# A change to a kernel

A Trainium2 kernel in raw Bass. Each change is traced through the code before it is run; then its result is given, and at the end why.

## The inputs

From the reference program:

~~~python
kernel_name = 'mk_early_fusion_embed_d2_tok_img512_r4_c29094'
~~~

The reference program's inputs, by name, type and shape:

~~~text
x: float32 [32, 3, 224, 224]
x_txt: int32 [32, 77]
L0_tok_conv_w: float32 [768, 128]
L0_tok_conv_b: float32 [128]
L0_tok_cls_token: float32 [1, 1, 128]
L0_tok_pos_embed: float32 [1, 197, 128]
L0_tok_ln1_w: float32 [4, 128]
L0_tok_ln1_b: float32 [4, 128]
L0_tok_qkv_w: float32 [4, 128, 384]
L0_tok_qkv_b: float32 [4, 384]
L0_tok_proj_w: float32 [4, 128, 128]
L0_tok_proj_b: float32 [4, 128]
L0_tok_ln2_w: float32 [4, 128]
L0_tok_ln2_b: float32 [4, 128]
L0_tok_fc1_w: float32 [4, 128, 256]
L0_tok_fc1_b: float32 [4, 256]
L0_tok_fc2_w: float32 [4, 256, 128]
L0_tok_fc2_b: float32 [4, 128]
L0_tok_norm_w: float32 [128]
L0_tok_norm_b: float32 [128]
L0_txt_word2sememe: float32 [8000, 512]
L0_txt_W: float32 [512, 128]
L0_attn_w_qkv: float32 [384, 128]
L0_attn_w_agg: float32 [128, 128]
L0_attn_b_agg: float32 [128]
L0_ffn_ln_in_g: float32 [128]
L0_ffn_ln_in_b: float32 [128]
L0_ffn_router_w: float32 [128, 16]
L0_ffn_router_b: float32 [16]
L0_ffn_ew1: float32 [16, 128, 512]
L0_ffn_eb1: float32 [16, 512]
L0_ffn_ew2: float32 [16, 512, 128]
L0_ffn_eb2: float32 [16, 128]
L0_ffn_sw1: float32 [128, 256]
L0_ffn_sb1: float32 [256]
L0_ffn_sw2: float32 [256, 128]
L0_ffn_sb2: float32 [128]
L0_ffn_ff_ln_g: float32 [128]
L0_ffn_ff_ln_b: float32 [128]
L0_ffn_ff_w1: float32 [128, 512]
L0_ffn_ff_b1: float32 [512]
L0_ffn_ff_w2: float32 [512, 128]
L0_ffn_ff_b2: float32 [128]
L1_attn_W_qkv: float32 [128, 384]
L1_attn_b_qkv: float32 [384]
L1_attn_W_out: float32 [128, 128]
L1_attn_b_out: float32 [128]
L1_attn_W_gate: float32 [128, 128]
L1_attn_b_gate: float32 [128]
L1_attn_pos_bias: float32 [43, 8]
L1_attn_scale_embed: float32 [43, 16]
L1_attn_if_gain: float32 [8]
L1_attn_disp_amp: float32 [8]
L1_ffn_Wg: float32 [128, 8]
L1_ffn_W1: float32 [8, 128, 256]
L1_ffn_b1: float32 [8, 256]
L1_ffn_W2: float32 [8, 256, 128]
L1_ffn_b2: float32 [8, 128]
~~~

## The kernel

This version passes the check below. Parts that the changes do not touch are left out, as marked.

~~~python
import math
from contextlib import ExitStack
import concourse.bass as bass
from concourse import mybir
F32 = mybir.dt.float32
BF16 = mybir.dt.bfloat16
I32 = mybir.dt.int32
ACT = mybir.ActivationFunctionType
ALU = mybir.AluOpType
AX = mybir.AxisListType
P = 128
BATCH = 32
HEADS, HD = 8, 16
SLOT = 32
EPS = 1e-5
LN_LINKS = 13
RSQRT_MAGIC = float(0x5F3759DF)
class Semaphores:
    FIRST = 110
    def __init__(self, nc, ctx):
        self.nc, self.ctx, self.next = nc, ctx, self.FIRST
    def take(self, name):
        self.next += 1
        return self.ctx.enter_context(self.nc.semaphore(name, num=self.next - 1))
    def finish(self):
        self.nc.all_engine_barrier(sems_to_clear=range(self.FIRST, self.next))
class Geometry:
    def __init__(self, tokens):
        self.tokens = tokens
        self.tiles = -(-tokens // P)
        self.start = [t * P for t in range(self.tiles - 1)] + [tokens - P]
        self.own = [0] * (self.tiles - 1) + [P - (tokens - (self.tiles - 1) * P)]
def rsqrt(e, linked, v, y, s):
    linked(e.tensor_scalar(y.bitcast(I32), v.bitcast(I32), -0.5, RSQRT_MAGIC, ALU.mult, ALU.add))
    for _ in range(3):
        linked(e.tensor_tensor(s, y, y, ALU.mult))
        linked(e.scalar_tensor_tensor(s, s, -0.5, v, ALU.mult, ALU.mult))
        linked(e.scalar_tensor_tensor(y, s, 1.5, y, ALU.add, ALU.mult))
def chain(e, sig):
    count = [0]
    def linked(ins):
        count[0] += 1
        ins.then_inc(sig, 1)
        e.wait_ge(sig, count[0])
    return linked, count
def attention_phase(nc, tag, H, tokens, group, layers, w, ident, identb, mask_in):
    geo = Geometry(tokens)
    T, nt = tokens, geo.tiles
    G, rounds = group, BATCH // group
    N = layers * rounds
    mlp = "fc1" in w
    wide = nt * T <= 512
    jobs = [(h, list(range(nt))) for h in range(HEADS)] if wide else \
        [(h, [t]) for h in range(HEADS) for t in range(nt)]
    Jb = len(jobs)
    J = G * Jb
    JW = (nt if wide else 1) * T
    PV_LAG = 3
    SLOTS = 6
    LOADS_BEFORE = ("m", 1, 0) if wide else ("m", 0, 0)
    FIRST_S = 14 if wide else 26
    def order_of(stages, upcoming):
        tick = [[] for _ in range(J + FIRST_S + Jb * G + 40)]
        b_end = J if "B" in stages else 0
        if "A" in stages:
            for g in range(G):
                at = g * (3 if wide else 5)
                tick[at].append(("yT", g, 0))
                tick[at + 1].append(("qk", g, 0))
                tick[at + 2].append(("v", g, 0))
                tick[at + 6].append(("split", g, 0))
                tick[(at if g in (0, G - 1) else at + 4) + 6].append(("stack", g, 0))
                for j in range(g * Jb, (g + 1) * Jb):
                    tick[FIRST_S + j].append(("s", g, j))
                tick[FIRST_S + (g + 1) * Jb + 2].append(("m", g, 0))
        if "B" in stages:
            for j in range(J):
                tick[j].append(("st", j // Jb, j))
                tick[j + PV_LAG].append(("pv", j // Jb, j))
            for g in range(G):
                end = (g + 1) * Jb + PV_LAG
                tick[end - 1].append(("os", g, 0))
                tick[end + 1].append(("o", g, 0))
                tick[end + 4].append(("oT", g, 0))
                tick[end + 6].append(("proj", g, 0))
        if "C" in stages:
            for g in range(G):
# ... lines 88 to 96 stand in the diff
        return order
    needs = {"yT": 1, "qk": 2, "v": 1, "m": 1, "o": 2, "oT": 1, "proj": 1, "y2T": 1, "fc1": 2, "fc2": 1}
    with ExitStack() as ctx:
        sems = Semaphores(nc, ctx)
        def sb(name, shape, dt=F32):
            return ctx.enter_context(nc.sbuf_tensor(f"{tag}_{name}", shape, dt))
        def signal(name):
            return sems.take(f"{tag}_{name}")
        Wqk = sb("Wqk", [P, 2, 2 * P])
        Wv = sb("Wv", [P, 2, P])
        bvm = sb("bvm", [P, 2, nt, P])
        colsA = sb("colsA", [P, 2, 8])
        rowp = sb("rowp", [P, 2, P])
        Wp = sb("Wp", [P, 2, P])
        if mlp:
            W1 = sb("W1", [P, 2, 2 * P])
            W2 = sb("W2", [P, 2, 2, P])
            colsC = sb("colsC", [P, 2, 8])
            rowf = sb("rowf", [P, 2, P])
        mask = sb("mask", [P, nt])
        table = sb("table", [P, 2])
        Z = sb("Z", [P, G, nt, P])
        yT = sb("yT", [P, G, T])
        qk32 = sb("qk32", [P, G, 2, T])
        rest = sb("rest", [P, G, 2, T])
        parts = sb("parts", [P, G, 2, 3, T], BF16)
        Mx = sb("Mx", [P, G, nt, HEADS])
        Mr = sb("Mr", [P, G, nt, HEADS])
        Mp = sb("Mp", [P, G, nt, 3, HEADS], BF16)
        MT = sb("MT", [3 * HEADS, G, T], BF16)
        QS = sb("QS", [P, 2, G, HEADS, T], BF16)
        KS = sb("KS", [P, 2, G, HEADS, T], BF16)
        VA = sb("VA", [P, 2, G, nt, HEADS, SLOT])
        PR = sb("PR", [P, SLOTS, JW])
        OS = sb("OS", [P, 2, T])
        RD = sb("RD", [P, 2, nt, 4])
        ON = sb("ON", [P, G, nt, P])
        OT = sb("OT", [P, G, nt, P])
        if mlp:
# ... lines 136 to 146 stand in the diff
        gready = [signal(f"gready{i}") for i in range(2)]
        gfree = [signal(f"gfree{i}") for i in range(2)]
        z2_ready = signal("z2_ready")
        yT_ready = signal("yT_ready")
        y2T_ready = signal("y2T_ready")
        qk_ready = signal("qk_ready")
        split1 = signal("split1")
        split2 = signal("split2")
        split3 = signal("split3")
        parts_ready = signal("parts_ready")
        spilled = [signal(f"spilled{g}") for g in range(G)]
        stacked = [signal(f"stacked{g}") for g in range(G)]
        v_ready = signal("v_ready")
        sready = [signal(f"sready{i}") for i in range(4)]
        sfree = [signal(f"sfree{i}") for i in range(4)]
        mp_ready = signal("mp_ready")
        mT_ready = signal("mT_ready")
        m_stacked = signal("m_stacked")
        p_ready = signal("p_ready")
        pv_done = signal("pv_done")
        os_ready = signal("os_ready")
        o_turned = signal("o_turned")
        on_ready = signal("on_ready")
        oT_ready = signal("oT_ready")
        h_biased = signal("h_biased")
        h_attn = signal("h_attn")
        h2_biased = signal("h2_biased")
        h_done = signal("h_done")
        hid_ready = signal("hid_ready")
        fc2_done = signal("fc2_done")
        own = signal("own")
        weights_in = signal("weights_in")
        numbers = range(gready[0].num, weights_in.num + 1)
        ready = sems.take(f"{tag}_ready")
        def group_of(r):
            return H[:, bass.ds(r * G, G), :, :]
        def weight_loads(to, stages, layers_of):
            def one(name, stage):
                return w[name][bass.ds(layers_of[stage], 1)]
            loads = []
            if "A" in stages:
                loads += [(Wqk[:, to, :], one("qkv", "A")[:, :, 0:2 * P].rearrange("o a b -> (o a) b")),
                          (Wv[:, to, :], one("qkv", "A")[:, :, 2 * P:3 * P].rearrange("o a b -> (o a) b")),
                          (bvm[:, to, :, :], one("bvm", "A").rearrange("o p t c -> (o p) t c")),
                          (colsA[:, to, :], one("cols", "A").rearrange("o a b -> (o a) b")),
                          (rowp[:, to, :], one("rows", "A")[:, 0, :].to_broadcast([P, P]))]
            if "B" in stages:
                loads += [(Wp[:, to, :], one("proj", "B").rearrange("o a b -> (o a) b"))]
            if "C" in stages:
                loads += [(W1[:, to, :], one("fc1", "C").rearrange("o a b -> (o a) b")),
                          (W2[:, to, :, :], one("fc2", "C").rearrange("o (c a) b -> (o a) c b", a=P)),
                          (colsC[:, to, :], one("cols", "C").rearrange("o a b -> (o a) b")),
                          (rowf[:, to, :], one("rows", "C")[:, 1, :].to_broadcast([P, P]))]
            return loads
        with nc.Block() as block:
            @block.vector
            def _(e):
                e.memset(KS[96:128, :, :, :, :], -1.0)
                e.memset(VA[:, :, :, :, :, :], 0.0)
                e.memset(table[:, :], 0.0)
            @block.sync
            def _(e):
                e.dma_start(mask[:, :], mask_in).then_inc(ready, 16)
                e.wait_ge(ready, 16)
        with nc.Block() as block:
            @block.vector
            def _(e):
                for b in range(2):
                    for t in range(nt):
                        e.tensor_copy(VA[:, b, :, t, :, HD],
                                      mask[:, t:t + 1].unsqueeze(2).to_broadcast([P, G, HEADS]))
        def one_round(block, stages, q, groups, upcoming, next_group, layers_of):
            order = order_of(stages, upcoming)
            use, uses = {}, 0
            for ev, g, _ in order:
                for i in range(needs.get(ev, 0)):
                    use[ev, g, i] = (uses % 2, uses // 2)
                    uses += 1
            qb = 1 - q
            scores = [x for x in order if x[0] in ("s", "st")]
            suse = {(ev, j): (u % 4, u // 4) for u, (ev, g, j) in enumerate(scores)}
            @block.sync
            def _(e):
                loads = weight_loads(1 - q, upcoming, layers_of)
                loads_at = order.index(LOADS_BEFORE if "A" in stages else order[0])
# ... lines 232 to 250 left out
                if "A" in stages:
# ... lines 252 to 264 left out
            def _(e):
                for ev, g, j in order:
                    if ev in ("yT", "y2T"):
                        z = Z[:, g, :, :]
                        if ev == "y2T":
                            z = Z2[:, g, :, :]
                            e.wait_ge(z2_ready, g + 1)
# ... lines 272 to 372 left out
                                         bank[:, t * P + o:(t + 1) * P], ACT.Identity,
                                         scale=cols[:, wcol:wcol + 1], bias=cols[:, bcol:bcol + 1])
                    a.then_inc(ready, 1)
                    e.wait_ge(ready, g + 1)
                    e.sem_inc(free, 1)
                for ev, g, j in order:
                    if ev == "yT":
                        turned(g, ev, yT[:, g, :], colsA[:, q, :], 2, 3, yT_ready)
                    if ev == "y2T":
                        turned(g, ev, y2T[:, g, :], colsC[:, q, :], 4, 5, y2T_ready)
                    if ev == "qk":
                        for x in range(2):
                            bank, free = filled(e, (ev, g, x))
                            e.activation(qk32[:, g, x, :], bank[:, 0:T], ACT.Identity,
                                         bias=colsA[:, q, x:x + 1]).then_inc(free, 1)
                        e.wait_ge(gfree[use[ev, g, 1][0]], use[ev, g, 1][1] + 1)
                        e.sem_inc(qk_ready, 1)
                    if ev == "st":
                        if j >= SLOTS:
                            e.wait_ge(pv_done, j - SLOTS + 1)
                        b, k = suse[ev, j]
                        e.wait_ge(sready[b], k + 1)
                        e.activation(PR[:, j % SLOTS, :], SB[b][:, 0:JW], ACT.Exp, scale=HD ** -0.5)\
                            .then_inc(sfree[b], 1)
                        e.wait_ge(sfree[b], k + 1)
                        e.sem_inc(p_ready, 1)
                    if ev == "os":
                        e.wait_ge(pv_done, (g + 1) * Jb)
                        if g > 0:
                            e.wait_ge(o_turned, g)
                        for x in range(2):
                            a = e.activation(OS[:, x, :], OB[x][:, 0:T], ACT.Identity)
                        a.then_inc(os_ready, 1)
                    if ev == "oT":
                        bank, free = filled(e, (ev, g, 0))
                        e.activation(OT[:, g, :, :].rearrange("p t c -> p (t c)"), bank[:, 0:nt * P],
                                     ACT.Identity).then_inc(oT_ready, 1)
                        e.wait_ge(oT_ready, g + 1)
                        e.sem_inc(free, 1)
                    if ev == "fc1":
                        if g > 1:
                            b, k = use["fc2", g - 2, 0]
                            e.wait_ge(gready[b], k + 1)
                        for x in range(2):
                            bank, free = filled(e, (ev, g, x))
                            e.activation(hid[:, g % 2, x, :], bank[:, 0:T], ACT.Gelu,
                                         bias=colsC[:, q, 6 + x:7 + x]).then_inc(free, 1)
                        e.wait_ge(gfree[use[ev, g, 1][0]], use[ev, g, 1][1] + 1)
                        e.sem_inc(hid_ready, 1)
                        if g == G - 1:
                            e.activation(table[:, 1:2], table[:, 0:1], ACT.Exp)
            @block.gpsimd
            def _(e):
                if "A" in stages:
                    hA = group_of(groups["A"])
                if "C" in stages:
                    hC = group_of(groups["C"])
                for ev, g, j in order:
                    if ev == "qk":
                        e.wait_ge(qk_ready, g + 1)
                        for x in range(2):
                            e.tensor_copy(parts[:, g, x, 2 * x, :], qk32[:, g, x, :]).then_inc(split1, 1)
                        for x in range(2):
                            e.wait_ge(split1, 2 * g + 1 + x)
                            e.tensor_tensor(rest[:, g, x, :], qk32[:, g, x, :], parts[:, g, x, 2 * x, :],
                                            ALU.subtract).then_inc(split2, 1)
                        e.wait_ge(split2, 2 * g + 2)
                        e.tensor_copy(parts[:, g, :, 1, :], rest[:, g, :, :]).then_inc(split3, 1)
                    if ev == "split":
                        e.tensor_tensor(hA[:, g, :, :], hA[:, g, :, :],
                                        rowp[:, q:q + 1, :].to_broadcast([P, nt, P]), ALU.add)\
                            .then_inc(h_biased, 1)
                    if ev == "y2T":
                        e.wait_ge(z2_ready, g + 1)
                        e.tensor_tensor(hC[:, g, :, :], hC[:, g, :, :],
                                        rowf[:, q:q + 1, :].to_broadcast([P, nt, P]), ALU.add)\
                            .then_inc(h2_biased, 1)
                if "A" in stages:
                    e.wait_ge(h_biased, G)
            @block.vector
# ... lines 453 to 485 stand in the diff
                            e.tensor_tensor(parts[:, g, x, 2 - 2 * x, :], rest[:, g, x, :], parts[:, g, x, 1, :],
                                            ALU.subtract).then_inc(parts_ready, 1)
                    if ev == "v":
                        bank, free = filled(e, (ev, g, 0))
                        for t in range(nt):
                            ins = e.scalar_tensor_tensor(
                                VA[:, q, g, t, :, 0:HD],
                                bank[:, t * P:(t + 1) * P].rearrange("p (h d) -> p h d", d=HD),
                                mask[:, t:t + 1], bvm[:, q, t, :].rearrange("p (h d) -> p h d", d=HD),
                                ALU.mult, ALU.add)
                        ins.then_inc(free, 1)
                    if ev == "s":
                        h, ts = jobs[j % Jb]
                        b, k = suse[ev, j]
                        e.wait_ge(sready[b], k + 1)
                        e.tensor_reduce(Mx[:, g, ts[0]:ts[-1] + 1, h],
                                        SB[b][:, 0:JW].rearrange("p (t k) -> p t k", k=T),
                                        AX.X, ALU.max).then_inc(sfree[b], 1)
                        if j % Jb == Jb - 1:
                            e.wait_ge(sfree[b], k + 1)
                            linked(e.tensor_copy(Mp[:, g, :, 0, :], Mx[:, g, :, :]))
                            linked(e.tensor_tensor(Mr[:, g, :, :], Mx[:, g, :, :], Mp[:, g, :, 0, :], ALU.subtract))
                            linked(e.tensor_copy(Mp[:, g, :, 1, :], Mr[:, g, :, :]))
                            e.tensor_tensor(Mp[:, g, :, 2, :], Mr[:, g, :, :], Mp[:, g, :, 1, :],
                                            ALU.subtract).then_inc(mp_ready, 1)
                    if ev == "m":
                        bank, free = filled(e, (ev, g, 0))
                        bb = bank[:, :].bitcast(BF16)
                        for t in range(nt):
                            o = geo.own[t]
                            ins = e.tensor_copy(MT[:, g, geo.start[t] + o:geo.start[t] + P],
                                                bb[0:3 * HEADS, t * P + o:(t + 1) * P])
                        ins.then_inc(mT_ready, 1)
                        e.wait_ge(mT_ready, g + 1)
                        e.sem_inc(free, 1)
                    if ev == "o":
                        for x in range(2):
                            bank, free = filled(e, (ev, g, x))
                            o4 = bank[:, 0:nt * P].rearrange("p (t h s) -> p t h s", t=nt, s=SLOT)
                            linked(e.reciprocal(RD[:, x, :, :], o4[:, :, :, HD]))
                            e.tensor_tensor(
                                ON[:, g, :, x * 64:(x + 1) * 64].rearrange("p t (h d) -> p t h d", d=HD),
                                o4[:, :, :, 0:HD], RD[:, x, :, :].unsqueeze(3).to_broadcast([P, nt, 4, HD]),
                                ALU.mult).then_inc(free, 1)
                        b, k = use[ev, g, 1]
                        e.wait_ge(gfree[b], k + 1)
                        e.sem_inc(on_ready, 1)
                    if ev == "proj":
                        bank, free = filled(e, (ev, g, 0))
                        e.tensor_tensor(hs["B"][:, g, :, :], bank[:, 0:nt * P].rearrange("p (t c) -> p t c", c=P),
                                        hs["B"][:, g, :, :], ALU.add).then_inc(free, 1)
                    if ev == "fc2":
                        e.wait_ge(h2_biased, g + 1)
                        bank, free = filled(e, (ev, g, 0))
                        e.tensor_tensor(hs["C"][:, g, :, :], bank[:, 0:nt * P].rearrange("p (t c) -> p t c", c=P),
                                        hs["C"][:, g, :, :], ALU.add).then_inc(free, 1)
        def in_flight(n):
            return ("A" if 0 <= n < N else "") + ("B" if 0 <= n - 1 < N else "") + ("C" if mlp and 0 <= n - 2 < N else "")
        def round_at(n, stages, q, upcoming):
            groups = {"A": (n + 2) % rounds, "B": (n + 1) % rounds, "C": n % rounds}
            next_group = (n + 3) % rounds
            layers_of = {"A": (n + 3) // rounds % layers, "B": (n + 2) // rounds % layers,
                         "C": (n + 1) // rounds % layers}
            with nc.Block(no_gpsimd_drain=True) as block:
                one_round(block, stages, q, groups, upcoming, next_group, layers_of)
            nc.all_engine_barrier(sems_to_clear=numbers)
        for n in (-1, 0, 1):
            round_at(n - 2, in_flight(n), n % 2, in_flight(n + 1))
        with nc.Fori(0, N // 2 - 1) as i:
            for p in range(2):
                stages = "ABC" if mlp else "AB"
                round_at(i * 2 + p, stages, p, stages)
        for n in (N, N + 1):
            if in_flight(n):
                round_at(n - 2, in_flight(n), n % 2, in_flight(n + 1))
        sems.finish()
def ffn_phase(nc, tag, src, dst, cfg, w, ident):
    E, chunks, act, act_ff = cfg["experts"], cfg["chunks"], cfg["act"], cfg.get("ff_chunks", 0)
    shared = cfg.get("shared", 0)
    inner, ffc = cfg["inner"], cfg.get("ff_chunks", 0)
# ... lines 566 to 569 left out
    GT = 4
# ... lines 571 to 573 left out
    with ExitStack() as ctx:
        sems = Semaphores(nc, ctx)
        def sb(name, shape, dt=F32):
            return ctx.enter_context(nc.sbuf_tensor(f"{tag}_{name}", shape, dt))
# ... lines 578 to 594 left out
        Z = sb("Z", [P, GT, P])
# ... lines 596 to 610 left out
        st6 = sb("st6", [P, GT, 6])
        mv = sb("mv", [P, GT, 2])
        var = sb("var", [P, GT])
        rs = sb("rs", [P, GT])
        tmp = sb("tmp", [P, GT])
# ... lines 616 to 655 left out
        def one_round(block, r, nt, rows):
            N = (nt - 1) * P + rows
            steps = []
            for u in range(len(units)):
                steps.append(("up", u))
                if u:
                    steps.append(("down", u - 1))
            steps.append(("down", len(units) - 1))
# ... lines 664 to 677 left out
            def _(e):
# ... lines 679 to 683 left out
                def turn(count):
                    e.wait_ge(z_ready, count)
                    general()
                    for t in range(nt):
                        mm = e.transpose(GB[:, t * P:t * P + rows], Z[0:rows, t, :], ident[0:rows, 0:rows])
# ... lines 689 to 775 left out
            def _(e):
                if inner:
                    e.wait_ge(z_ready, 1)
                    e.tensor_tensor(out[0:rows, 0:nt, :], x_of(), Y[0:rows, 0:nt, :], ALU.add)\
                        .then_inc(x_ready, 1)
                    e.wait_ge(x_ready, 1)
                    e.tensor_tensor(out[0:rows, 0:nt, :], out[0:rows, 0:nt, :],
                                    FB2[0:rows, :].unsqueeze(1).to_broadcast([rows, nt, P]), ALU.add)\
                        .then_inc(x_ready, 1)
            @block.vector
            def _(e):
                linked, _n = chain(e, own)
                def norm(x, y):
                    for t in range(nt):
                        ins = e.bn_stats(st6[0:rows, t, :], x[:, t, :])
                    linked(ins)
                    for t in range(nt):
                        ins = e.bn_aggr(mv[0:rows, t, :], st6[0:rows, t, :])
                    linked(ins)
                    linked(e.tensor_scalar(var[0:rows, 0:nt], mv[0:rows, 0:nt, 1], EPS, None, ALU.add))
                    rsqrt(e, linked, var[0:rows, 0:nt], rs[0:rows, 0:nt], tmp[0:rows, 0:nt])
                    for t in range(nt):
                        ins = e.tensor_scalar(y[0:rows, t, :], x[:, t, :], mv[0:rows, t, 0:1],
                                              rs[0:rows, t:t + 1], ALU.subtract, ALU.mult)
                    return ins
                if inner:
                    linked(norm(x_of(), Y))
                    norm(Y[0:rows, 0:nt, :], Z).then_inc(z_ready, 1)
                else:
                    norm(x_of(), Z).then_inc(z_ready, 1)
                L, G_, C, PK = (a[0:rows, 0:nt, :] for a in (lg, gate, comb, pick))
                e.wait_ge(gready, 2)
                linked(e.tensor_tensor(L, GB[0:rows, 0:nt * E].rearrange("p (t e) -> p t e", e=E),
                                       RB[0:rows, :].unsqueeze(1).to_broadcast([rows, nt, E]), ALU.add))
# ... lines 810 to 814 left out
                linked(e.tensor_reduce(tot[0:rows, 0:nt], pe_[0:rows, 0:nt, :], AX.X, ALU.add))
# ... lines 816 to 830 left out
                linked(e.tensor_tensor(PK, PK, L, ALU.add))
# ... lines 832 to 838 left out
                for u in range(U):
                    e.wait_ge(y_filled, u + 1)
                    e.wait_ge(y_added, u + 1)
                    for t in range(nt):
                        ins = e.scalar_tensor_tensor(acc[0:rows, t, :], YB[u % 2][0:rows, t * P:(t + 1) * P],
                                                     comb[0:rows, t, u:u + 1], acc[0:rows, t, :],
                                                     ALU.mult, ALU.add)
                    ins.then_inc(y_added, 1)
                e.wait_ge(y_added, U + 1)
                if ffc:
                    norm(acc[0:rows, 0:nt, :], Z).then_inc(z_ready, 1)
                    e.wait_ge(x_ready, 2)
                    linked(e.tensor_tensor(out[0:rows, 0:nt, :], out[0:rows, 0:nt, :], acc[0:rows, 0:nt, :], ALU.add))
                    e.wait_ge(y_filled, U + 1)
                    e.tensor_tensor(out[0:rows, 0:nt, :],
                                    YB[U % 2][0:rows, 0:nt * P].rearrange("p (t c) -> p t c", c=P),
                                    out[0:rows, 0:nt, :], ALU.add).then_inc(out_ready, 1)
                else:
                    e.tensor_tensor(out[0:rows, 0:nt, :], acc[0:rows, 0:nt, :], x_of(), ALU.add)\
# ... lines 858 to 880 left out
def dilated_phase(nc, tag, src, dst, w, ident, group=2):
    T = w["tokens"]
    geo = Geometry(T)
    nt = geo.tiles
# ... lines 885 to 889 left out
    G, rounds = group, BATCH // group
    KO = NO * HEADS
    with ExitStack() as ctx:
        sems = Semaphores(nc, ctx)
        def sb(name, shape, dt=F32):
            return ctx.enter_context(nc.sbuf_tensor(f"{tag}_{name}", shape, dt))
# ... lines 896 to 909 left out
        Z = sb("Z", [P, G, nt, P])
# ... lines 911 to 924 left out
        st6 = sb("st6", [P, G, nt, 6])
        mv = sb("mv", [P, G, nt, 2])
        var = sb("var", [P, G * nt])
        rs = sb("rs", [P, G * nt])
        tmp = sb("tmp", [P, G * nt])
        banks = [ctx.enter_context(nc.psum_tensor(f"{tag}_ps{i}", [P, 512], F32)) for i in range(8)]
        SB, GB, BB, AB = banks[0:3], banks[3:5], banks[5:7], banks[7]
        order = [("ln", g, 0) for g in range(G)]
        order += [(ev, g, 0) for g in range(G) for ev in ("yT", "qkv")]
        for g in range(G):
            for i in range(NO):
                order.append(("sc", g, i))
                if g and i in (4, 14, 20):
                    order.append((("soft", "norm", "AT")[(4, 14, 20).index(i)], g - 1, 0))
            order.append(("strips", g, 0))
        for g in range(G):
            for i in range(NO):
                order.append(("pv", g, i))
                if g == 0 and G > 1 and i in (4, 14, 20):
                    order.append((("soft", "norm", "AT")[(4, 14, 20).index(i)], G - 1, 0))
            order.append(("gated", g, 0))
            order.append(("proj", g, 0))
        needs = {"yT": 1, "qkv": 4, "soft": nt, "AT": NS, "proj": 1}
        use, uses = {}, 0
        for ev, g, _ in order:
# ... lines 950 to 984 left out
        with nc.Block() as block:
# ... lines 986 to 991 left out
            def _(e):
# ... lines 993 to 998 left out
                e.tensor_scalar(se[:, :], se[:, :], 1.0, HD ** -0.5, ALU.add, ALU.mult).then_inc(built, 1)
                e.tensor_tensor(eff[:, :], pb[:, :, 1], pb[:, :, 2], ALU.mult).then_inc(built, 1)
                e.wait_ge(built, 3)
                e.tensor_tensor(eff[:, :], eff[:, :], pb[:, :, 0], ALU.add)
# ... lines 1003 to 1005 left out
        def one_round(block, r):
# ... lines 1007 to 1015 left out
            def _(e):
# ... lines 1017 to 1030 left out
                for ev, g, i in order:
                    if ev == "yT":
                        e.wait_ge(z_ready, g + 1)
                        bank, done = bank_of((ev, g, 0))
                        for t in range(nt):
                            mm = e.transpose(bank[:, t * P:(t + 1) * P], Z[:, g, t, :], ident[:, :])
# ... lines 1037 to 1137 left out
            def _(e):
                for g in range(G):
                    e.wait_ge(z_ready, g + 1)
                    e.tensor_tensor(out[:, g, :, :], xb(g), bo[:, :].unsqueeze(1).to_broadcast([P, nt, P]),
                                    ALU.add).then_inc(x_ready, 1)
            @block.vector
            def _(e):
# ... lines 1145 to 1147 left out
                for ev, g, i in order:
                    if ev == "ln" and g == 0:
                        for x in range(G):
                            for t in range(nt):
                                ins = e.bn_stats(st6[:, x, t, :], xb(x)[:, t, :])
                        linked(ins)
                        for x in range(G):
                            for t in range(nt):
                                ins = e.bn_aggr(mv[:, x, t, :], st6[:, x, t, :])
                        linked(ins)
                        linked(e.tensor_scalar(var[:, :], mv[:, :, :, 1].rearrange("p g t -> p (g t)"),
                                               EPS, None, ALU.add))
                        rsqrt(e, linked, var[:, :], rs[:, :], tmp[:, :])
                        for x in range(G):
                            for t in range(nt):
                                ins = e.tensor_scalar(Z[:, x, t, :], xb(x)[:, t, :], mv[:, x, t, 0:1],
                                                      rs[:, x * nt + t:x * nt + t + 1], ALU.subtract, ALU.mult)
# ... lines 1165 to 1175 left out
                    if ev == "soft":
                        if g > 0:
                            e.wait_ge(AT_ready, g)
                        for t in range(nt):
                            bank, free = filled(e, (ev, g, t))
                            e.tensor_tensor(sm4[:, t], bank[:, 0:KO].rearrange("p (o h) -> p o h", h=HEADS),
                                            mask[:, t, :].unsqueeze(2).to_broadcast([P, NO, HEADS]),
                                            ALU.add).then_inc(free, 1)
# ... lines 1184 to 1191 left out
                    if ev == "norm":
                        e.wait_ge(e_ready, g + 1)
                        linked(e.tensor_reduce(tot[:, :, :], smh, AX.X, ALU.add))
# ... lines 1195 to 1208 left out
                    if ev == "gated":
                        linked(e.tensor_scalar(gt[:, g, :], gt[:, g, :], cols[:, 6:7], cols[:, 6:7],
                                               ALU.mult, ALU.add))
# ... lines 1212 to 1214 left out
                    if ev == "proj":
                        e.wait_ge(x_ready, g + 1)
                        bank, free = filled(e, (ev, g, 0))
                        e.tensor_tensor(out[:, g, :, :], bank[:, 0:nt * P].rearrange("p (t c) -> p t c", c=P),
                                        out[:, g, :, :], ALU.add).then_inc(out_ready, 1)
# ... lines 1220 to 1235 left out
def embed_phase(nc, H, hA, w, ident, group=4):
    GRID, PX, CH = 14, 16, 3
    geo = Geometry(GRID * GRID + 1)
    nt, T = geo.tiles, geo.tokens
# ... lines 1240 to 1242 left out
    G, rounds = group, BATCH // group
    with ExitStack() as ctx:
        sems = Semaphores(nc, ctx)
        def sb(name, shape, dt=F32):
            return ctx.enter_context(nc.sbuf_tensor(f"emb_{name}", shape, dt))
# ... lines 1248 to 1285 left out
        with nc.Block() as block:
# ... lines 1287 to 1292 left out
            def _(e):
# ... lines 1294 to 1297 left out
                e.tensor_tensor(idx[:, :], idx[:, :], low[:, :], ALU.add).then_inc(set_up, 1)
                e.wait_ge(set_up, 2)
                e.tensor_scalar(idx[:, :], idx[:, :], 0.0, float(w["vocab"] - 1), ALU.max, ALU.min)
        def one_round(block, r):
            order = []
            for i in range(G + 2):
                if i < G:
                    order.append(("emb", i))
                    order.append(("txt", i))
                if 1 <= i <= G:
                    order.append(("turn", i - 1))
                    order.append(("prod", i - 1))
# ... lines 1310 to 1384 left out
            def _(e):
                linked, _n = chain(e, own)
                e.tensor_copy(idg[:, :], idx[:, bass.ds(r * G, G)]).then_inc(id_ready, 1)
                for ev, g in order:
                    if ev == "txt":
                        e.wait_ge(gathered[g], 16)
                        linked(e.tensor_reduce(sums[:, g:g + 1], TX[:, g, :], AX.X, ALU.add))
                        linked(e.tensor_scalar(sums[:, g:g + 1], sums[:, g:g + 1], 1e-6, P ** -0.5,
                                               ALU.add, ALU.mult))
                        e.reciprocal(sums[:, g:g + 1], sums[:, g:g + 1]).then_inc(sum_ready, 1)
                    if ev == "turn":
                        e.wait_ge(tb_filled, g + 1)
                        h = H[:, bass.ds(r * G + g, 1), :, :].rearrange("p o t c -> p (o t) c")
                        e.tensor_tensor(h, TB[g % 2][:, 0:nt * P].rearrange("p (t c) -> p t c", c=P),
                                        pos[:, :, :], ALU.add).then_inc(h_ready, 1)
# ... lines 1400 to 1404 left out
def final_norm_phase(nc, H, hA, wb, group=4):
    geo = Geometry(197)
    nt, T, G, rounds = geo.tiles, geo.tokens, group, BATCH // group
    with ExitStack() as ctx:
        sems = Semaphores(nc, ctx)
        def sb(name, shape):
            return ctx.enter_context(nc.sbuf_tensor(f"fin_{name}", shape, F32))
        W = sb("W", [P, 2, P])
        N = sb("N", [P, G, nt, P])
        st6 = sb("st6", [P, G, nt, 6])
        mv = sb("mv", [P, G, nt, 2])
        var, rs, tmp = (sb(x, [P, G * nt]) for x in ("var", "rs", "tmp"))
# ... lines 1417 to 1428 left out
        with nc.Fori(0, rounds) as r:
            with nc.Block(no_gpsimd_drain=True) as block:
                @block.vector
                def _(e):
# ... lines 1433 to 1435 left out
                    for g in range(G):
                        for t in range(nt):
                            ins = e.bn_stats(st6[:, g, t, :], h(g)[:, t, :])
                    linked(ins)
                    for g in range(G):
                        for t in range(nt):
                            ins = e.bn_aggr(mv[:, g, t, :], st6[:, g, t, :])
                    linked(ins)
                    linked(e.tensor_scalar(var[:, :], mv[:, :, :, 1].rearrange("p g t -> p (g t)"), EPS, None,
                                           ALU.add))
                    rsqrt(e, linked, var[:, :], rs[:, :], tmp[:, :])
                    for g in range(G):
                        for t in range(nt):
                            ins = e.tensor_scalar(N[:, g, t, :], h(g)[:, t, :], mv[:, g, t, 0:1],
                                                  rs[:, g * nt + t:g * nt + t + 1], ALU.subtract, ALU.mult)
# ... lines 1451 to 1454 left out
                def _(e):
                    for g in range(G):
                        e.wait_ge(n_ready, g + 1)
                        e.tensor_tensor(N[:, g, :, :], N[:, g, :, :], W[:, 1:2, :].to_broadcast([P, nt, P]),
                                        ALU.add).then_inc(out_ready, 1)
# ... lines 1460 to 1612 left out
~~~

## The check

Each version is built for the chip and then run in the instruction-level simulator with its race detector on. The run must end, and the outputs must be finite and agree with the reference within bounds. A version can fail by a data race, a semaphore race, a deadlock, NaN or inf, wrong values, a read of memory that it has not written, or a refusal by the build. The simulator fills memory that was never written with NaN and refuses most reads of bytes that still belong to an earlier tile. The race detector takes semaphore waits and drains, with what follows from them, as order. Queue order serves between TensorE's matmuls and transposes, except in the row-tile case below; on another engine it does not order a compute instruction's write after an earlier compute instruction's read, whatever the distance. It also counts as data races, when nothing orders them, two engines on one PSUM bank and 32-partition quadrant, reads included; two matmuls from different row tiles of one tiling mode into one bank and quadrant; and two Pool instructions in which different Q7 cores both read or both write the same 16 partitions, the cores being counted from each operand's start partition. A wait on an engine's compute instruction covers its earlier compute instructions. Most reads of SBUF or PSUM bytes last written under another tensor's name are refused, padding included.

## Change 1, to the kernel above

~~~diff
--- before.py
+++ after.py
@@ -88,9 +88,13 @@
                 tick[11 + 5 * g].append(("y2T", g, 0))
                 tick[max(b_end, 16) + 1 + 4 * g].append(("fc1", g, 0))
                 tick[max(b_end, 16) + 6 + 4 * g].append(("fc2", g, 0))
-            tick[1].append(("lnC", 0, 0))
+                tick[8 + 2 * g].append(("z2", g, 0))
+            tick[0].append(("statsC", 0, 0))
         if "A" in upcoming:
-            tick[3 * G + 4].append(("lnA", 0, 0))
+            tick[3].append(("statsA", 0, 0))
+            tick[max(5 * G - 5, 8)].append(("z", 0, 0))
+        if "A" in upcoming or "C" in stages:
+            tick[6].append(("rsqrt", 0, 0))
         order = []
         for t in tick:
             order += t
@@ -136,11 +140,11 @@
             Z2 = sb("Z2", [P, G, nt, P])
             y2T = sb("y2T", [P, G, T])
             hid = sb("hid", [P, 2, 2, T])
-        st6 = sb("st6", [P, G * nt, 6])
-        mv = sb("mv", [P, G * nt, 2])
-        var = sb("var", [P, G * nt])
-        rs = sb("rs", [P, G * nt])
-        tmp = sb("tmp", [P, G * nt])
+        st6 = sb("st6", [P, 2 * G * nt, 6])
+        mv = sb("mv", [P, 2 * G * nt, 2])
+        var = sb("var", [P, 2 * G * nt])
+        rs = sb("rs", [P, 2 * G * nt])
+        tmp = sb("tmp", [P, 2 * G * nt])
         banks = [ctx.enter_context(nc.psum_tensor(f"{tag}_ps{i}", [P, 512], F32)) for i in range(8)]
         SB, OB, GB = banks[0:4], banks[4:6], banks[6:8]
         scr = nc.dram_tensor(f"{tag}_scr", (G, P, 2, 3, T), BF16).ap()
@@ -453,33 +457,37 @@
             def _(e):
                 linked, links = chain(e, own)
                 hs = {s: group_of(groups[s]) for s in stages}
-                def statistics(h):
+                slots = {"A": 0, "C": G * nt}
+                def statistics(h, k):
                     for i in range(G * nt):
-                        ins = e.bn_stats(st6[:, i, :], h[:, i // nt, i % nt, :])
+                        ins = e.bn_stats(st6[:, k + i, :], h[:, i // nt, i % nt, :])
                     linked(ins)
                     for i in range(G * nt):
-                        ins = e.bn_aggr(mv[:, i, :], st6[:, i, :])
+                        ins = e.bn_aggr(mv[:, k + i, :], st6[:, k + i, :])
                     linked(ins)
-                    linked(e.tensor_scalar(var[:, :], mv[:, :, 1], EPS, None, ALU.add))
-                    rsqrt(e, linked, var[:, :], rs[:, :], tmp[:, :])
-                def normalised(h, g, out):
+                def normalised(h, k, g, out):
                     for t in range(nt):
-                        i = g * nt + t
+                        i = k + g * nt + t
                         ins = e.tensor_scalar(out[:, t, :], h[:, g, t, :], mv[:, i, 0:1], rs[:, i:i + 1],
                                               ALU.subtract, ALU.mult)
                     return ins
                 for ev, g, j in order:
-                    if ev == "lnA":
-                        h = group_of(next_group)
-                        statistics(h)
+                    if ev == "statsC":
+                        statistics(hs["C"], slots["C"])
+                    if ev == "statsA":
+                        statistics(group_of(next_group), slots["A"])
+                    if ev == "rsqrt":
+                        k0 = 0 if "A" in upcoming else slots["C"]
+                        k1 = slots["C"] + G * nt if "C" in stages else G * nt
+                        linked(e.tensor_scalar(var[:, k0:k1], mv[:, k0:k1, 1], EPS, None, ALU.add))
+                        rsqrt(e, linked, var[:, k0:k1], rs[:, k0:k1], tmp[:, k0:k1])
+                    if ev == "z":
                         if "A" in stages:
                             e.wait_ge(yT_ready, G)
                         for i in range(G):
-                            normalised(h, i, Z[:, i, :, :])
-                    if ev == "lnC":
-                        statistics(hs["C"])
-                        for i in range(G):
-                            normalised(hs["C"], i, Z2[:, i, :, :]).then_inc(z2_ready, 1)
+                            normalised(group_of(next_group), slots["A"], i, Z[:, i, :, :])
+                    if ev == "z2":
+                        normalised(hs["C"], slots["C"], g, Z2[:, g, :, :]).then_inc(z2_ready, 1)
                     if ev == "split":
                         e.wait_ge(split3, g + 1)
                         for x in range(2):
~~~

### Trace

1. The hunks in order.
- `order_of`: `lnC` at tick 1 becomes `statsC` at tick 0, plus `z2` per group at tick 8+2g. `lnA` at tick 3G+4 becomes `statsA` at tick 3 and `z` at tick max(5G-5, 8). A shared `rsqrt` event is added at tick 6.
- Buffers: `st6`, `mv`, `var`, `rs` and `tmp` double to 2·G·nt slots.
- Vector stream: `statistics` and `normalised` take a slot offset k, `rsqrt` works on columns k0:k1, `z` writes `Z` after `yT_ready`, and `z2` writes `Z2` and increments `z2_ready`.

2. Which events exist in which round? `statsC` and `z2` stand under `"C" in stages`, `statsA` and `z` under `"A" in upcoming`, and `rsqrt` under either. With MLP the rounds run as follows.
- n=-1: stages "", upcoming "A". The order is statsA, rsqrt, z.
- n=0: "A", upcoming "AB".
- n=1: "AB", upcoming "ABC".
- Loop: "ABC" with upcoming "ABC".
- n=N: "BC", upcoming "C".
- n=N+1: "C", upcoming "".

`order[0]`, which the sync stream uses when "A" is absent, exists in each. Without MLP, n=N has stage "B" and neither statistics nor rsqrt, and n=N+1 is skipped by `if in_flight(n)`.

3. Does `rsqrt` ever cover a slot whose statistics were not written? `k0 = 0 if "A" in upcoming else slots["C"]` and `k1 = slots["C"] + G * nt if "C" in stages else G * nt`. Take G=4, nt=2, so C starts at 8.
- n=-1, 0, 1 give 0:8, filled by statsA.
- The loop gives 0:16, filled by both.
- n=N and n=N+1 give 8:16, filled by statsC.

The ticks are 0 and 3 for the statistics and 6 for rsqrt, so no uninitialised column is read. The readers `z` (from tick 8) and `z2` (tick 8+2g) use k=0 and k=8, inside those ranges, which closes this.

4. Same-engine read after write on Vector. The Trainium skill's Vector engine page says that the pipeline drain does not make this safe and a semaphore is needed. The last `bn_stats` is `linked`, so its wait covers the earlier ones. The last `bn_aggr` is linked as well, and so are the `var` op and all ten `rsqrt` instructions. Hence `mv` and `rs` are settled before `z` and `z2`. `own` counts 2 + 2 + 11 = 15 links here, and `linked` takes its wait value from `count[0]`, so moving other linked work between these calls keeps the values consistent.

The constant `LN_LINKS = 13` matches the old single normalisation, 2 + 1 + 10. No printed line uses it, and `links` has no printed use either. A use in the left-out lines cannot be seen, and nothing printed rests on it.

5. Write after read on Vector. In a round `statsC` writes slots 8..15 and `statsA` writes 0..7 of `st6` and `mv`, which are disjoint. `var`, `rs` and `tmp` are written only in the single `rsqrt`; inside it each step waits. The old code reused `rs` for both normalisations; the new one does not. Between rounds, `nc.all_engine_barrier(sems_to_clear=numbers)` separates the reads of `mv` and `rs` in `z` from the next writes.

6. Is `Z` overwritten while TensorE still transposes it? `z` waits `e.wait_ge(yT_ready, G)` when "A" is in stages. `turned` increments `yT_ready` from the scalar stream after it evacuates the bank that the transposes filled; the filling and waiting lines are left out and untouched. When "A" is not in stages (n=-1) no `yT` exists, and skipping the wait is right. All G groups are covered, so the whole of `Z` is free.

7. Can that wait deadlock? The last `yT` is at tick 3(G-1) in the wide form or 5(G-1) otherwise. `z` is at max(5G-5, 8). In the non-wide form with G=4 both are at tick 15. There `yT` is appended in the `"A" in stages` block, ahead of the `"A" in upcoming` block, so it stands earlier in `order`. Every engine walks the same `order`, and the printed waits refer to events standing earlier. Vector at `z` has already issued all earlier releases, such as those of `v`, `split`, `s` and `m`. No cycle forms. The tick list has J + FIRST_S + Jb·G + 40 entries, so the index is in range.

8. `z2` against `y2T`. For G=4, `z2` stands at 8, 10, 12, 14 and `y2T` at 11, 16, 21, 26. For any g, 8+2g < 11+5g. The consumer's printed line is `e.wait_ge(z2_ready, g + 1)`, and `z2_ready` gets one increment per group, on the last tile of `normalised`, in g order. The first trip gives value 1 for g=0, a middle trip 3 for g=2, the last 4. A wait on that increment covers the earlier tile.

9. Pool modifies `hC[:, g]` in place at `y2T`. Could this overtake a Vector read? `z2` for the same g reads `hs["C"][:, g]` and then increments `z2_ready`; Pool waits g+1 on it. `statsC` reads every group at tick 0, and its reads are earlier Vector instructions, already waited for through `linked`. A later `z2` for g=1 touches `hC[:, 1]`, which Pool has not released yet. `fc2` on Vector waits `h2_biased` of its own group, and stands at tick at least 22+4g, after `z2` of that group. No overlap remains.

10. `statsA` now reads `group_of(next_group)` at tick 3 instead of 3G+4. Does anything write that group in this round? Writers touch groups n+2 (A, Pool bias), n+1 (B, `proj`) and n (C, Pool and `fc2`), modulo rounds; the read is n+3. With four or more rounds these are distinct. With exactly four rounds the group was C in the previous round, finished before the barrier. The actual `group` values are left out, but the previous code read the same group in the same round, ahead of its `fc2` updates too; so a collision with three rounds would not be introduced by the tick change. The C group was B in the previous round, and its `proj` result likewise precedes the barrier.

11. Legality. `rs[:, k0:k1].bitcast(I32)` keeps 4-byte elements and starts at a multiple of 4 bytes. All inputs start at partition 0, so no quadrant mismatch arises. `mv[:, k0:k1, 1]` is a strided read like the former `mv[:, :, 1]`. The operand widths agree: k1-k0 columns in `var`, `rs` and `tmp`. `group_of(next_group)` is called again for every `z` group; it only builds another dynamic slice of `H`, the form already used.

12. Space. For G=4, nt=2 the growth per partition is 192 + 64 + 3·32 = 352 bytes. The total cannot be formed from the printed lines, and the growth is small.

13. Weighing. No fault was found. The riskiest new access is the `z` write into `Z`, placed as early as the tick of the last `yT`; `e.wait_ge(yT_ready, G)` closes it, and the append order rules out a cycle. Second is the delayed `z2`, closed by `z2_ready` per group. What remains uncertain is a hidden use of `LN_LINKS` or the old event names in left-out lines. The forecast is that the version passes.

Verdict before the run: it passes the check (chance of passing: 90 in 100).

### Result

The version passed the check.

## Why change 1 passed

A near version read memory that it had not written, or went out of bounds:

~~~text
RuntimeError: Attempt to read data for sbuf tensor att_rs (id: 95) accessed memory that's potentially conflicting with
  - vit_VA (line 106, 
~~~

From that version to this one:

~~~diff
--- before.py
+++ after.py
@@ -93,5 +93,5 @@
         if "A" in upcoming:
             tick[3].append(("statsA", 0, 0))
-            tick[5 * G - 5].append(("z", 0, 0))
+            tick[max(5 * G - 5, 8)].append(("z", 0, 0))
         if "A" in upcoming or "C" in stages:
             tick[6].append(("rsqrt", 0, 0))
~~~

The easiest place to break is the reader `z` overtaking the shared `rsqrt`, which now stands at `tick[6]` whatever G is. All engines walk one list, so `z` must stand at a later tick. Its natural place, `5 * G - 5`, depends on G: 15 for G=4, but 5 for G=2 and 0 for G=1. The passing line `tick[max(5 * G - 5, 8)]` puts a floor of 8 under it, after `statsA` at 3 and `rsqrt` at 6. `z2` at `8 + 2 * g` has the same floor built in.

The near version differs only in that floor, and it stopped on a read of `att_rs` over bytes tied to `vit_VA`. That is `normalised` taking `rs[:, i:i + 1]` before any `rsqrt` had written it under that name. The `att` phase therefore likely has a group of at most 2; its call is not printed. With a group of 2, the order in the first round, `n=-1`, would be `statsA`, `z`, `rsqrt`. The rule that refuses the read is the check's: most reads of bytes last written under another tensor's name are refused.

With the order right, completion is covered by `linked`: each step of `rsqrt` waits on `own` before `z` is issued. The column range is right too, since `k0:k1` takes in only slots whose statistics ran this round.

On a chip. No chip run of this version is shown, and a pass in the simulator leaves that open.

The trace in hindsight. The forecast was right. Step 3 decided it: it set the statistics at 0 and 3, `rsqrt` at 6 and the reader `z` "from tick 8", the very order the near version lost. Step 4 added the waits. One detail of step 7 is false: with its G=4 in the non-wide form, `s` starts at tick 26 and `m` comes later still, so their releases do not precede `z` at tick 15; its conclusion does not need them. Steps 3, 7, 8 and 12 worked with G=4, a guess, where `5 * G - 5` is 15 and the floor does nothing; a group of 2 or 1 was not tried, so step 13 ranked the `Z` overwrite first instead of the read of `rs`. The pass settles the doubts about `LN_LINKS`, old event names in left-out lines, space, and the earlier read of the next group, as far as the simulator goes.

To carry over. When a producer is moved to a fixed place in a schedule and its reader's place is a formula of a size, evaluate the formula at the smallest size any caller may use, in the first round, and check that the reader still comes later.
